# A change to a kernel

A Trainium2 kernel in raw Bass. Each change is traced through the code before it is run; then its result is given, and at the end why.

## The inputs

The reference program's inputs, by name, type and shape:

~~~text
x: float32 [4, 512, 512]
ctx_2048: float32 [4, 64, 512]
mask_BxS2_bk0: bool [4, 64]
L0_attn_Wq: float32 [2048, 512]
L0_attn_Wk: float32 [512, 512]
L0_attn_Wv: float32 [512, 512]
L0_attn_Wo: float32 [512, 2048]
L0_ffn_router_weight: float32 [8, 512]
L0_ffn_router_bias: float32 [8]
L0_ffn_gate_up_proj: float32 [8, 512, 1024]
L0_ffn_gate_up_proj_bias: float32 [8, 1024]
L0_ffn_down_proj: float32 [8, 512, 512]
L0_ffn_down_proj_bias: float32 [8, 512]
~~~

## The kernel

This version passes the check below. Parts that the changes do not touch are left out, as marked.

~~~python
from contextlib import ExitStack
import numpy as np
import concourse.bass as bass
from concourse import mybir
F32 = mybir.dt.float32
F32R = mybir.dt.float32r
U32 = mybir.dt.uint32
U8 = mybir.dt.uint8
ALU = mybir.AluOpType
ACT = mybir.ActivationFunctionType
AX = mybir.AxisListType
P = 128
B, L, D = 4, 512, 512
T = B * L
TT = T // P
DC = D // P
HQ, HKV, HD = 32, 8, 64
G = HQ // HKV
QB = L // P
MEM = 64
E, I = 8, 512
IB = I // P
EPS = 1e-5
NEG = -3.0e38
MASKED = -1e30
ALPHA, LIMIT = 1.702, 7.0
GROUPS = HKV
HEADS = B * G
PASSES = ((0, 0), (0, 1), (1, 0))
P_AT = [0, P, 3 * P, 6 * P]
P_LEN = 10 * P
PT_ZERO = 4 * P
PT_AT = [0, 5 * P, 9 * P, 8 * P]
PT_LEN = 12 * P
UNITS = [[(0, 0), (0, 1), (0, 2), (0, 3)], [(1, 1), (1, 2), (1, 3), (3, 3)], [(2, 2), (2, 3)]]
UNIT_PT = [0, PT_AT[1], PT_AT[2]]
def wait(eng, sem, value):
    if isinstance(value, int) and value <= 0:
        return
    eng.wait_ge(sem, value)
def ln_stats(nc, dve, s, pre, t, src, stats, mv, var_eps):
    k = t % 2
    nc.vector.bn_stats(stats[:, k, :], src).then_inc(s[pre + "stat_done"], 1)
    dve.wait_ge(s[pre + "stat_done"], t + 1)
    wait(dve, s[pre + "norm_done"], t - 1)
    nc.vector.bn_aggr(mv[:, k, :], stats[:, k, :]).then_inc(s[pre + "aggr_done"], 1)
    dve.wait_ge(s[pre + "aggr_done"], t + 1)
    nc.vector.tensor_scalar(var_eps[:, k:k + 1], mv[:, k, 1:2], EPS, None, ALU.add).then_inc(s[pre + "eps_done"], 1)
def ln_rstd(nc, pool, s, pre, t, var_eps, half, rstd):
    k = t % 2
    pool.wait_ge(s[pre + "eps_done"], t + 1)
    nc.gpsimd.tensor_tensor(rstd[:, k:k + 1], var_eps[:, k:k + 1], half[:, :], ALU.pow).then_inc(s[pre + "rstd_done"], 1)
def ln_norm(nc, dve, s, pre, t, src, dst, mv, rstd):
    k = t % 2
    dve.wait_ge(s[pre + "rstd_done"], t + 1)
    nc.vector.tensor_scalar(dst, src, mv[:, k, 0:1], rstd[:, k:k + 1], ALU.subtract, ALU.mult).then_inc(s[pre + "norm_done"], 1)
def decoder_layer(nc, x, ctx, mem_mask, wq, wk, wv, wo, router_w, router_b, gu_w, gu_b, down_w, down_b,
                  cos_t, sin_t, causal_t, ident_t, iota_t, out):
    stack = ExitStack()
    with stack:
        def sb(name, shape, dt=F32):
            return stack.enter_context(nc.sbuf_tensor(name, shape, dt))
        def sem(name):
            return stack.enter_context(nc.semaphore(name))
        x_res = sb("x_res", [P, TT, D])
        xn = [sb("xn_hi", [P, DC, T], F32R), sb("xn_lo", [P, DC, T], F32R)]
        ident = sb("ident", [P, P])
        stats = sb("stats", [P, 2, 6])
        mv = sb("mv", [P, 2, 2])
        var_eps = sb("var_eps", [P, 2])
        half = sb("half", [P, 1])
        rstd = sb("rstd", [P, 2])
        bank = [stack.enter_context(nc.psum_tensor(f"bank{i}", [P, 512], F32)) for i in range(8)]
# ... lines 74 to 76 left out
        def sa(name, shape, dt=F32):
            return attn.enter_context(nc.sbuf_tensor(name, shape, dt))
# ... lines 79 to 101 left out
        ln_out = probs
        S_BANK, T_BANK, O_BANK, PJ_BANK, WO_BANK = bank[0:3], bank[3:5], bank[5], bank[6], bank[7]
# ... lines 104 to 110 left out
        def settled(eng):
            eng.nop(nofuse=True)
# ... lines 113 to 243 left out
        def act_split(dst, src, sem_):
            nc.scalar.activation(dst, src, ACT.Copy).then_inc(sem_, 1)
# ... lines 246 to 329 left out
        def dve_lo(dst, src, hi, sem_):
            nc.vector.tensor_tensor(dst, src, hi.bitcast(F32), ALU.subtract).then_inc(sem_, 1)
# ... lines 332 to 466 left out
        with nc.Block() as block:
# ... lines 468 to 535 left out
            def _(dve):
# ... lines 537 to 543 left out
                for t in range(TT + 1):
# ... lines 545 to 547 left out
                    if t >= 1:
                        wait(dve, s["lnt_done"], t - 2)
                        ln_norm(nc, dve, s, "", t - 1, x_res[:, t - 1, :], ln_out[:, (t - 1) % 2, 0:D], mv, rstd)
# ... lines 551 to 574 left out
            def _(pool):
                nc.gpsimd.memset(half[:, :], -0.5).then_inc(s["half_done"], 1)
                pool.wait_ge(s["half_done"], 1)
                for t in range(TT):
                    ln_rstd(nc, pool, s, "", t, var_eps, half, rstd)
# ... lines 580 to 593 left out
        def st(name, shape, dt=F32):
            return stack.enter_context(nc.sbuf_tensor(name, shape, dt))
        ctx_raw = st("ctx_raw", [P, B, D])
        ctx_hi = st("ctx_hi", [P, B, D], F32R)
        ctx_lo = st("ctx_lo", [P, B, D], F32R)
        ctx_t = st("ctx_t", [P, B, DC, MEM])
        mask_u8 = st("mask_u8", [P, B * MEM], U8)
        mask_f = st("mask_f", [P, B, MEM])
        mask_scale = st("mask_scale", [P, B, MEM])
        mask_add = st("mask_add", [P, B, MEM])
        valid = st("valid", [P, B])
        ln_t = st("ln_t", [P, 2, D])
        ln_h = st("ln_h", [P, 2, D])
        xt = st("xt", [P, DC, P])
        mv_h = st("mv_h", [P, 2, 2])
        var_eps_h = st("var_eps_h", [P, 2])
        rstd_h = st("rstd_h", [P, 2])
        stats_h = st("stats_h", [P, 2, 6])
        m_sc = st("m_sc", [P, MEM])
        m_neg = st("m_neg", [P, 3])
        m_inv = st("m_inv", [P, 2])
        a_st = st("a_st", [P, P], F32R)
        rw_raw = st("rw_raw", [E, D])
        rw_t = st("rw_t", [P, DC, 2 * E], F32R)
        rb = st("rb", [P, E])
        iota = st("iota", [P, E])
        logits = st("logits", [P, 2, E])
        top = st("top", [P, 8])
        top_at = st("top_at", [P, 8], U32)
        top_f = st("top_f", [P, 2])
        gate2 = st("gate2", [P, 6])
        pick = st("pick", [P, 2, E])
        share = st("share", [P, TT, E])
# ... lines 627 to 629 left out
        gu_raw = st("gu_raw", [P, 2, DC, 2 * P])
# ... lines 631 to 634 left out
        bias = st("bias", [P, 2, 2])
# ... lines 636 to 640 left out
        for pre in ("m_", "h_"):
            names2 += [pre + e for e in ("stat_done", "aggr_done", "eps_done", "rstd_done", "norm_done")]
        names2 += ["mem_in", "mask_in", "rw_in", "small_in", "bd_in", "ctx_hi_done", "ctx_lo_done", "ctx_tr", "ctx_t_done",
# ... lines 644 to 647 left out
                   "share_e_done",
# ... lines 649 to 651 left out
        UNITS_E = E * IB
        STEPS = IB * B
        def pe_setup2(pe):
            pe.wait_ge(z["mem_in"], 32)
            for b in range(B):
                for c in range(DC):
                    last = nc.tensor.transpose(bank[b % 2][:, 2 * P * (b // 2) + c * MEM:2 * P * (b // 2) + (c + 1) * MEM],
                                               ctx_raw[0:MEM, b, c * P:(c + 1) * P], ident[0:MEM, 0:MEM])
            last.then_inc(z["ctx_tr"], 1)
            pe.wait_ge(z["rw_in"], 16)
            for c in range(DC):
                last = nc.tensor.transpose(bank[2][:, c * E:(c + 1) * E], rw_raw[:, c * P:(c + 1) * P], ident[0:E, 0:E])
            last.then_inc(z["rw_tr"], 1)
        M_TR, M_SC, A_TR, A_OUT, H_TR, H_LOG, S_TR, S_OUT = bank
        def pe_a(pe, t):
            b = t // QB
            pe.wait_ge(z["m_norm_done"], t + 1)
            wait(pe, z["mt_done"], t)
            for c in range(DC):
                last = nc.tensor.transpose(M_TR[:, c * P:(c + 1) * P], ln_t[:, t % 2, c * P:(c + 1) * P], ident[:, :])
            last.then_inc(z["mt_tr"], 1)
            pe.wait_ge(z["mt_done"], t + 1)
            wait(pe, z["m1"], t)
            for c in range(DC):
                last = nc.tensor.matmul(M_SC[:, 0:MEM], xt[:, c, :], ctx_t[:, b, c, :], start=(c == 0), stop=(c == DC - 1))
            last.then_inc(z["msc_done"], 1)
        def pe_b(pe, t):
            b = t // QB
            pe.wait_ge(z["mexp_done"], t + 1)
            wait(pe, z["at_lo"], t)
            nc.tensor.transpose(A_TR[0:MEM, 0:P], m_sc[:, :], ident[:, :]).then_inc(z["at_tr"], 1)
            pe.wait_ge(z["at_lo"], t + 1)
            wait(pe, z["x_mem"], t)
            nc.tensor.matmul(A_OUT[:, :], a_st[:, :], ctx_hi[:, b, :], start=True, stop=False)
            nc.tensor.matmul(A_OUT[:, :], a_st[:, :], ctx_lo[:, b, :], start=False, stop=True).then_inc(z["read_done"], 1)
        def pe_c(pe, t):
            pe.wait_ge(z["h_norm_done"], t + 1)
            wait(pe, z["ht_lo"], t)
            for c in range(DC):
                last = nc.tensor.transpose(H_TR[:, c * P:(c + 1) * P], ln_h[:, t % 2, c * P:(c + 1) * P], ident[:, :])
            last.then_inc(z["ht_tr"], 1)
            pe.wait_ge(z["ht_lo"], t + 1)
            wait(pe, z["l2"], t)
            for a in range(2):
                for c in range(DC):
                    last = nc.tensor.matmul(H_LOG[:, 0:2 * E], xn[a][:, c, t * P:(t + 1) * P], rw_t[:, c, :],
                                            start=(a == 0 and c == 0), stop=(a == 1 and c == DC - 1))
            last.then_inc(z["log_done"], 1)
        def pe_d(pe, t):
            pe.wait_ge(z["share_done"], t + 1)
            wait(pe, z["st_done"], t)
            nc.tensor.transpose(S_TR[0:E, 0:P], share[:, t, :], ident[:, :]).then_inc(z["st_tr"], 1)
            pe.wait_ge(z["st_done"], t + 1)
            wait(pe, z["x_bias"], t)
            nc.tensor.matmul(S_OUT[:, :], share_t[:, :], down_bias[:, :], start=True, stop=True).then_inc(z["bias_mm"], 1)
        def act_a(act, t):
            act.wait_ge(z["mt_tr"], t + 1)
            wait(act, z["msc_done"], t)
            nc.scalar.activation(xt[:, :, :], M_TR[:, :].rearrange("p (c n) -> p c n", c=DC), ACT.Copy).then_inc(z["mt_done"], 1)
        def act_b(act, t):
            act.wait_ge(z["m3"], t + 1)
            nc.scalar.activation(m_sc[:, :], m_sc[:, :], ACT.Exp, bias=m_neg[:, 1:2], accum_out=m_neg[:, 2:3]).then_inc(z["mexp_done"], 1)
            act.wait_ge(z["at_tr"], t + 1)
            wait(act, z["read_done"], t)
            act_split(a_st[0:MEM, :], A_TR[0:MEM, 0:P], z["at_hi"])
        def act_c(act, t):
            act.wait_ge(z["ht_tr"], t + 1)
            act_split(xn[0][:, :, t * P:(t + 1) * P], H_TR[:, :].rearrange("p (c n) -> p c n", c=DC), z["ht_hi"])
            act.wait_ge(z["diff_done"], t + 1)
            nc.scalar.activation(gate2[:, 1:2], gate2[:, 0:1], ACT.Exp).then_inc(z["gexp_done"], 1)
        def act_d(act, t):
            act.wait_ge(z["st_tr"], t + 1)
            wait(act, z["bias_mm"], t)
            nc.scalar.activation(share_t[:, :], S_TR[0:E, 0:P], ACT.Copy).then_inc(z["st_done"], 1)
        def dve_b1(dve, t):
            b = t // QB
            dve.wait_ge(z["msc_done"], t + 1)
            wait(dve, z["at_tr"], t)
            nc.vector.tensor_tensor(m_sc[:, :], M_SC[:, 0:MEM], mask_scale[:, b, :], ALU.mult).then_inc(z["m1"], 1)
            dve.wait_ge(z["m1"], t + 1)
            nc.vector.tensor_tensor_reduce(out=m_sc[:, :], in0=m_sc[:, :], in1=mask_add[:, b, :], scale=1.0, scalar=NEG,
                                           op0=ALU.add, op1=ALU.max, accum_out=m_neg[:, 0:1]).then_inc(z["m2"], 1)
            dve.wait_ge(z["m2"], t + 1)
            nc.vector.tensor_scalar(m_neg[:, 1:2], m_neg[:, 0:1], -1.0, None, ALU.mult).then_inc(z["m3"], 1)
        def dve_b2(dve, t):
            b = t // QB
            dve.wait_ge(z["mexp_done"], t + 1)
            nc.vector.reciprocal(m_inv[:, 0:1], m_neg[:, 2:3]).then_inc(z["msum_inv"], 1)
            dve.wait_ge(z["msum_inv"], t + 1)
            nc.vector.tensor_tensor(m_inv[:, 1:2], m_inv[:, 0:1], valid[:, b:b + 1], ALU.mult).then_inc(z["m_inv_done"], 1)
            dve.wait_ge(z["at_hi"], t + 1)
            nc.vector.tensor_tensor(a_st[MEM:P, :], A_TR[0:MEM, 0:P], a_st[0:MEM, :].bitcast(F32), ALU.subtract).then_inc(z["at_lo"], 1)
        def dve_b3(dve, t):
            dve.wait_ge(z["read_done"], t + 1)
            dve.wait_ge(z["m_inv_done"], t + 1)
            nc.vector.scalar_tensor_tensor(out=x_res[:, t, :], in0=A_OUT[:, :], scalar=m_inv[:, 1:2], in1=x_res[:, t, :],
                                           op0=ALU.mult, op1=ALU.add).then_inc(z["x_mem"], 1)
        def dve_c1(dve, t):
            dve.wait_ge(z["ht_hi"], t + 1)
            dve_lo(xn[1][:, :, t * P:(t + 1) * P], H_TR[:, :].rearrange("p (c n) -> p c n", c=DC), xn[0][:, :, t * P:(t + 1) * P], z["ht_lo"])
        def dve_c2(dve, t):
            dve.wait_ge(z["log_done"], t + 1)
            nc.vector.tensor_tensor(logits[:, 0, :], H_LOG[:, 0:E], rb[:, :], ALU.add).then_inc(z["l1"], 1)
            dve.wait_ge(z["l1"], t + 1)
            nc.vector.tensor_tensor(logits[:, 1, :], H_LOG[:, E:2 * E], logits[:, 0, :], ALU.add).then_inc(z["l2"], 1)
            dve.wait_ge(z["l2"], t + 1)
            nc.vector.max(top[:, :], logits[:, 1, :]).then_inc(z["top_done"], 1)
            dve.wait_ge(z["top_done"], t + 1)
            nc.vector.tensor_tensor(gate2[:, 0:1], top[:, 1:2], top[:, 0:1], ALU.subtract).then_inc(z["diff_done"], 1)
            nc.vector.max_index(top_at[:, :], top[:, :], logits[:, 1, :]).then_inc(z["topi_done"], 1)
            dve.wait_ge(z["topi_done"], t + 1)
            nc.vector.tensor_copy(top_f[:, :], top_at[:, 0:2]).then_inc(z["topf_done"], 1)
            dve.wait_ge(z["gexp_done"], t + 1)
            nc.vector.tensor_scalar(gate2[:, 2:3], gate2[:, 1:2], 1.0, None, ALU.add).then_inc(z["g1"], 1)
            dve.wait_ge(z["g1"], t + 1)
            nc.vector.reciprocal(gate2[:, 3:4], gate2[:, 2:3]).then_inc(z["g2"], 1)
            dve.wait_ge(z["g2"], t + 1)
            nc.vector.tensor_tensor(gate2[:, 4:5], gate2[:, 3:4], gate2[:, 1:2], ALU.mult).then_inc(z["g3"], 1)
            dve.wait_ge(z["topf_done"], t + 1)
            dve.wait_ge(z["g3"], t + 1)
            for k in range(2):
                nc.vector.tensor_scalar(pick[:, k, :], iota[:, :], top_f[:, k:k + 1], gate2[:, 3 + k:4 + k], ALU.is_equal, ALU.mult).then_inc(z["p1"], 1)
            dve.wait_ge(z["p1"], 2 * t + 2)
            nc.vector.tensor_tensor(share[:, t, :], pick[:, 0, :], pick[:, 1, :], ALU.add).then_inc(z["share_done"], 1)
        def dve_d(dve, t):
            dve.wait_ge(z["bias_mm"], t + 1)
            nc.vector.tensor_tensor(x_res[:, t, :], S_OUT[:, :], x_res[:, t, :], ALU.add).then_inc(z["x_bias"], 1)
# ... lines 779 to 792 left out
        def act_weights(act, e, ib):
            k, u = ib % 2, IB * e + ib
            act.wait_ge(z[f"gu_in{k}"], raw_in(ib, e))
            wait(act, z["dn_mm"], 4 * B * (u - 1))
            act_split(gu[0][:, k, :, :, :].rearrange("p c s i -> p c i s"), gu_raw[:, k, :, :].rearrange("p c (i s) -> p c i s", s=2), z["gu_hi_done"])
            act_split(dn[0][:, k, :], dn_raw[:, k, :], z["dn_hi_done"])
        def pool_weights(pool, e, ib):
            k, u = ib % 2, IB * e + ib
            pool.wait_ge(z[f"gu_in{k}"], raw_in(ib, e))
            pool.wait_ge(z["gu_hi_done"], u + 1)
            nc.gpsimd.tensor_tensor(gu[1][:, k, :, :, :].rearrange("p c s i -> p c i s"), gu_raw[:, k, :, :].rearrange("p c (i s) -> p c i s", s=2),
                                    gu[0][:, k, :, :, :].rearrange("p c s i -> p c i s").bitcast(F32), ALU.subtract).then_inc(z["gu_lo_done"], 1)
            pool.wait_ge(z["dn_hi_done"], u + 1)
            nc.gpsimd.tensor_tensor(dn[1][:, k, :], dn_raw[:, k, :], dn[0][:, k, :].bitcast(F32), ALU.subtract).then_inc(z["dn_lo_done"], 1)
# ... lines 807 to 874 left out
        def pe_expert(pe, e, final):
            for st_ in range(STEPS):
                if st_ + 1 < STEPS:
                    pe_gu(pe, e, st_ + 1)
                elif not final:
                    pe_gu(pe, e + 1, 0)
                pe_dn(pe, e, st_)
        def act_expert(act, e, final):
            for st_ in range(STEPS):
                if st_ + 1 < STEPS:
                    act_step(act, e, st_ + 1)
                elif not final:
                    act_step(act, e + 1, 0)
                if st_ % B == 1 and not (final and st_ // B == IB - 1):
                    act_weights(act, *next_unit(e, st_ // B))
        def dve_expert(dve, e, final):
            wait(dve, z["x_moe"], QB * STEPS * e)
            nc.vector.tensor_copy(share_e[:, :, :], share_of(e)).then_inc(z["share_e_done"], 1)
# ... lines 893 to 910 left out
        def pool_expert(pool, e, final):
            for ib in range(IB):
                if not (final and ib == IB - 1):
                    pool_weights(pool, *next_unit(e, ib))
        with nc.Block() as block:
            @block.sync
            def _(sp):
# ... lines 918 to 930 left out
                for b in range(B):
                    sp.wait_ge(z["x_moe"], QB * (E * STEPS - B + b + 1))
                    sp.dma_start(outr[:, b * QB:(b + 1) * QB, :], x_res[:, b * QB:(b + 1) * QB, :]).then_inc(z["out_done"], 16)
                sp.wait_ge(z["out_done"], 16 * B)
            @block.tensor
            def _(pe):
                pe_setup2(pe)
                pe.wait_ge(z["ctx_t_done"], 2)
                pe.wait_ge(z["ctx_lo_done"], 1)
                pe.wait_ge(z["rw_lo_done"], 1)
                pe.wait_ge(z["bd_in"], 16)
                for t in range(TT + 3):
                    if t < TT:
                        pe_a(pe, t)
                    if 1 <= t < TT + 1:
                        pe_b(pe, t - 1)
                    if 2 <= t < TT + 2:
                        pe_c(pe, t - 2)
                    if t >= 3:
                        pe_d(pe, t - 3)
                pe.wait_ge(z["x_bias"], TT)
                pe_gu(pe, 0, 0)
                pe_expert(pe, 0, False)
                with pe.Fori(1, E - 1) as e:
                    pe_expert(pe, e, False)
                pe_expert(pe, E - 1, True)
            @block.scalar
            def _(act):
                act.wait_ge(z["mem_in"], 32)
                act_split(ctx_hi[:, :, :], ctx_raw[:, :, :], z["ctx_hi_done"])
                act.wait_ge(z["ctx_tr"], 1)
                for k in range(2):
                    for half_ in range(2):
                        done = nc.scalar.activation(ctx_t[:, k + 2 * half_, :, :], bank[k][:, 2 * P * half_:2 * P * (half_ + 1)].rearrange("p (c m) -> p c m", c=DC), ACT.Copy)
                    done.then_inc(z["ctx_t_done"], 1)
                act.wait_ge(z["rw_tr"], 1)
                act_split(rw_t[:, :, 0:E], bank[2][:, 0:DC * E].rearrange("p (c e) -> p c e", c=DC), z["rw_hi_done"])
                for t in range(TT + 3):
                    if t < TT:
                        act_a(act, t)
                    if 1 <= t < TT + 1:
                        act_b(act, t - 1)
                    if 2 <= t < TT + 2:
                        act_c(act, t - 2)
                    if t >= 3:
                        act_d(act, t - 3)
                act_weights(act, 0, 0)
# ... lines 978 to 983 left out
            def _(dve):
                dve.wait_ge(z["mask_in"], 16)
                nc.vector.tensor_copy(mask_f[:, :, :], mask_u8[:, :].rearrange("p (b m) -> p b m", b=B)).then_inc(z["mask_f_done"], 1)
                dve.wait_ge(z["mask_f_done"], 1)
                nc.vector.tensor_scalar(mask_scale[:, :, :], mask_f[:, :, :], float(np.float32(1.0) / np.sqrt(np.float32(D))), None, ALU.mult).then_inc(z["mask_tab"], 1)
                nc.vector.tensor_scalar(mask_add[:, :, :], mask_f[:, :, :], -1.0, -MASKED, ALU.add, ALU.mult).then_inc(z["mask_tab"], 1)
                nc.vector.reduce_max(valid[:, :], mask_f[:, :, :], AX.X).then_inc(z["mask_tab"], 1)
                dve.wait_ge(z["ctx_hi_done"], 1)
                dve_lo(ctx_lo[:, :, :], ctx_raw[:, :, :], ctx_hi[:, :, :], z["ctx_lo_done"])
                dve.wait_ge(z["rw_hi_done"], 1)
                dve_lo(rw_t[:, :, E:2 * E], bank[2][:, 0:DC * E].rearrange("p (c e) -> p c e", c=DC), rw_t[:, :, 0:E], z["rw_lo_done"])
                dve.wait_ge(z["mask_tab"], 3)
                dve.wait_ge(z["small_in"], 32)
                for t in range(TT + 3):
                    a, b_, c_, d_ = t < TT, 1 <= t < TT + 1, 2 <= t < TT + 2, t >= 3
                    if a:
                        ln_stats(nc, dve, z, "m_", t, x_res[:, t, :], stats, mv, var_eps)
                    if c_:
                        ln_stats(nc, dve, z, "h_", t - 2, x_res[:, t - 2, :], stats_h, mv_h, var_eps_h)
                    if b_:
                        dve_b1(dve, t - 1)
                    if a:
                        wait(dve, z["mt_tr"], t - 1)
                        ln_norm(nc, dve, z, "m_", t, x_res[:, t, :], ln_t[:, t % 2, :], mv, rstd)
                    if c_:
                        wait(dve, z["ht_tr"], t - 3)
                        ln_norm(nc, dve, z, "h_", t - 2, x_res[:, t - 2, :], ln_h[:, t % 2, :], mv_h, rstd_h)
                    if b_:
                        dve_b2(dve, t - 1)
                    if c_:
                        dve_c1(dve, t - 2)
                    if b_:
                        dve_b3(dve, t - 1)
                        dve.wait_ge(z["x_mem"], t)
                    if c_:
                        dve_c2(dve, t - 2)
                    if d_:
                        dve_d(dve, t - 3)
                dve.wait_ge(z["share_done"], TT)
                dve_bias(dve, 0, 0)
                dve_gu(dve, 0, 0)
                dve_act(dve, 0, 0)
                dve_al(dve, 0, 0)
                dve_expert(dve, 0, False)
# ... lines 1028 to 1031 left out
            def _(pool):
                for t in range(TT + 2):
                    if t < TT:
                        ln_rstd(nc, pool, z, "m_", t, var_eps, half, rstd)
                    if t >= 2:
                        ln_rstd(nc, pool, z, "h_", t - 2, var_eps_h, half, rstd_h)
                pool_weights(pool, 0, 0)
                pool_expert(pool, 0, False)
                with pool.Fori(1, E - 1) as e:
                    pool_expert(pool, e, False)
                pool_expert(pool, E - 1, True)
_INS = ["x", "ctx_2048", "mask_BxS2_bk0", "L0_attn_Wq", "L0_attn_Wk", "L0_attn_Wv", "L0_attn_Wo",
# ... lines 1044 to 1053 left out
    iota = np.broadcast_to(np.arange(E, dtype=np.float32), (P, E)).copy()
    return {"cos": cos, "sin": sin, "causal": causal, "ident": np.eye(P, dtype=np.float32), "iota": iota}
def kernel(**inputs):
# ... lines 1057 to 1065 left out
    for name, a in arrays.items():
        args.append(nc.dram_tensor(name, a.shape, mybir.dt.from_np(a.dtype), kind="ExternalInput").ap())
    out = nc.dram_tensor("out", (B, L, D), F32, kind="ExternalOutput").ap()
# ... lines 1069 to 1072 left out
~~~

## The check

Each version is built for the chip and then run in the instruction-level simulator with its race detector on. The run must end, and the outputs must be finite and agree with the reference within bounds. A version can fail by a data race, a semaphore race, a deadlock, NaN or inf, wrong values, a read of memory that it has not written, or a refusal by the build. The simulator fills memory that was never written with NaN and refuses most reads of bytes that still belong to an earlier tile.

## Change 1, to the kernel above

~~~diff
--- before.py
+++ after.py
@@ -46,14 +46,12 @@
     nc.vector.bn_aggr(mv[:, k, :], stats[:, k, :]).then_inc(s[pre + "aggr_done"], 1)
     dve.wait_ge(s[pre + "aggr_done"], t + 1)
     nc.vector.tensor_scalar(var_eps[:, k:k + 1], mv[:, k, 1:2], EPS, None, ALU.add).then_inc(s[pre + "eps_done"], 1)
-def ln_rstd(nc, pool, s, pre, t, var_eps, half, rstd):
+def ln_norm(nc, pool, s, pre, t, src, dst, mv, var_eps, half, rstd):
     k = t % 2
     pool.wait_ge(s[pre + "eps_done"], t + 1)
     nc.gpsimd.tensor_tensor(rstd[:, k:k + 1], var_eps[:, k:k + 1], half[:, :], ALU.pow).then_inc(s[pre + "rstd_done"], 1)
-def ln_norm(nc, dve, s, pre, t, src, dst, mv, rstd):
-    k = t % 2
-    dve.wait_ge(s[pre + "rstd_done"], t + 1)
-    nc.vector.tensor_scalar(dst, src, mv[:, k, 0:1], rstd[:, k:k + 1], ALU.subtract, ALU.mult).then_inc(s[pre + "norm_done"], 1)
+    pool.wait_ge(s[pre + "rstd_done"], t + 1)
+    nc.gpsimd.tensor_scalar(dst, src, mv[:, k, 0:1], rstd[:, k:k + 1], ALU.subtract, ALU.mult).then_inc(s[pre + "norm_done"], 1)
 def decoder_layer(nc, x, ctx, mem_mask, wq, wk, wv, wo, router_w, router_b, gu_w, gu_b, down_w, down_b,
                   cos_t, sin_t, causal_t, ident_t, iota_t, out):
     stack = ExitStack()
@@ -545,9 +543,6 @@
                     if t < TT:
                         dve.wait_ge(s[f"x_in{t // QB}"], 16)
                         ln_stats(nc, dve, s, "", t, x_res[:, t, :], stats, mv, var_eps)
-                    if t >= 1:
-                        wait(dve, s["lnt_done"], t - 2)
-                        ln_norm(nc, dve, s, "", t - 1, x_res[:, t - 1, :], ln_out[:, (t - 1) % 2, 0:D], mv, rstd)
                     if t >= 3:
                         ln_lo(t - 3)
                     if t == 6:
@@ -576,7 +571,8 @@
                 nc.gpsimd.memset(half[:, :], -0.5).then_inc(s["half_done"], 1)
                 pool.wait_ge(s["half_done"], 1)
                 for t in range(TT):
-                    ln_rstd(nc, pool, s, "", t, var_eps, half, rstd)
+                    wait(pool, s["lnt_done"], t - 1)
+                    ln_norm(nc, pool, s, "", t, x_res[:, t, :], ln_out[:, t % 2, 0:D], mv, var_eps, half, rstd)
                 pool.wait_ge(s["const_in"], 48)
                 for r in range(3):
                     pool_rope(pool, 0, r, 0)
@@ -609,9 +605,9 @@
         var_eps_h = st("var_eps_h", [P, 2])
         rstd_h = st("rstd_h", [P, 2])
         stats_h = st("stats_h", [P, 2, 6])
-        m_sc = st("m_sc", [P, MEM])
-        m_neg = st("m_neg", [P, 3])
-        m_inv = st("m_inv", [P, 2])
+        m_sc = st("m_sc", [P, 2, MEM])
+        m_neg = st("m_neg", [P, 2, 3])
+        m_inv = st("m_inv", [P, 2, 2])
         a_st = st("a_st", [P, P], F32R)
         rw_raw = st("rw_raw", [E, D])
         rw_t = st("rw_t", [P, DC, 2 * E], F32R)
@@ -627,6 +623,7 @@
         share_e = st("share_e", [P, TT, 1])
         share_t = st("share_t", [E, P])
         down_bias = st("down_bias", [E, D])
+        bias_out = st("bias_out", [P, 2, D])
         gu_raw = st("gu_raw", [P, 2, DC, 2 * P])
         dn_raw = st("dn_raw", [P, 2, D])
         bias_raw = st("bias_raw", [P, 2, 2])
@@ -645,137 +642,178 @@
                    "mt_tr", "mt_done", "msc_done", "m1", "m2", "m3", "mexp_done", "msum_inv", "m_inv_done", "at_tr", "at_hi", "at_lo",
                    "read_done", "x_mem", "ht_tr", "ht_hi", "ht_lo", "log_done", "l1", "l2", "top_done", "topi_done", "diff_done",
                    "gexp_done", "g1", "g2", "g3", "topf_done", "p1", "share_done", "st_tr", "st_done", "bias_mm", "x_bias",
-                   "share_e_done",
+                   "share_e_done", "bias_out_done",
                    "gu_in0", "gu_in1", "gu_hi_done", "gu_lo_done", "dn_hi_done", "dn_lo_done", "bias_done", "gu_mm", "gate_done", "up_done",
                    "sig_done", "glu_done", "act_done", "ah_done", "al_done", "dn_mm", "x_moe", "out_done"]
         z = {name: sem("z_" + name) for name in names2}
         UNITS_E = E * IB
         STEPS = IB * B
-        def pe_setup2(pe):
+        M_TR, M_SC, A_TR, A_OUT, H_TR, H_LOG, S_TR, S_OUT = bank
+        def pe_setup(pe):
             pe.wait_ge(z["mem_in"], 32)
             for b in range(B):
                 for c in range(DC):
-                    last = nc.tensor.transpose(bank[b % 2][:, 2 * P * (b // 2) + c * MEM:2 * P * (b // 2) + (c + 1) * MEM],
-                                               ctx_raw[0:MEM, b, c * P:(c + 1) * P], ident[0:MEM, 0:MEM])
+                    at = 2 * P * (b // 2) + c * MEM
+                    last = nc.tensor.transpose((S_TR, S_OUT)[b % 2][:, at:at + MEM], ctx_raw[0:MEM, b, c * P:(c + 1) * P], ident[0:MEM, 0:MEM])
             last.then_inc(z["ctx_tr"], 1)
             pe.wait_ge(z["rw_in"], 16)
             for c in range(DC):
-                last = nc.tensor.transpose(bank[2][:, c * E:(c + 1) * E], rw_raw[:, c * P:(c + 1) * P], ident[0:E, 0:E])
+                last = nc.tensor.transpose(A_TR[:, c * E:(c + 1) * E], rw_raw[:, c * P:(c + 1) * P], ident[0:E, 0:E])
             last.then_inc(z["rw_tr"], 1)
-        M_TR, M_SC, A_TR, A_OUT, H_TR, H_LOG, S_TR, S_OUT = bank
-        def pe_a(pe, t):
-            b = t // QB
+        def pe_m_trans(pe, t):
             pe.wait_ge(z["m_norm_done"], t + 1)
             wait(pe, z["mt_done"], t)
             for c in range(DC):
                 last = nc.tensor.transpose(M_TR[:, c * P:(c + 1) * P], ln_t[:, t % 2, c * P:(c + 1) * P], ident[:, :])
             last.then_inc(z["mt_tr"], 1)
+        def pe_m_scores(pe, t):
+            if t == 0:
+                pe.wait_ge(z["ctx_t_done"], 2)
             pe.wait_ge(z["mt_done"], t + 1)
-            wait(pe, z["m1"], t)
+            wait(pe, z["m1"], t - 1)
             for c in range(DC):
-                last = nc.tensor.matmul(M_SC[:, 0:MEM], xt[:, c, :], ctx_t[:, b, c, :], start=(c == 0), stop=(c == DC - 1))
+                last = nc.tensor.matmul(M_SC[:, (t % 2) * MEM:(t % 2 + 1) * MEM], xt[:, c, :], ctx_t[:, t // QB, c, :], start=(c == 0), stop=(c == DC - 1))
             last.then_inc(z["msc_done"], 1)
-        def pe_b(pe, t):
-            b = t // QB
+        def pe_a_trans(pe, t):
+            if t == 0:
+                pe.wait_ge(z["rw_lo_done"], 1)
             pe.wait_ge(z["mexp_done"], t + 1)
             wait(pe, z["at_lo"], t)
-            nc.tensor.transpose(A_TR[0:MEM, 0:P], m_sc[:, :], ident[:, :]).then_inc(z["at_tr"], 1)
+            nc.tensor.transpose(A_TR[0:MEM, 0:P], m_sc[:, t % 2, :], ident[:, :]).then_inc(z["at_tr"], 1)
+        def pe_read(pe, t):
+            if t == 0:
+                pe.wait_ge(z["ctx_lo_done"], 1)
             pe.wait_ge(z["at_lo"], t + 1)
             wait(pe, z["x_mem"], t)
-            nc.tensor.matmul(A_OUT[:, :], a_st[:, :], ctx_hi[:, b, :], start=True, stop=False)
-            nc.tensor.matmul(A_OUT[:, :], a_st[:, :], ctx_lo[:, b, :], start=False, stop=True).then_inc(z["read_done"], 1)
-        def pe_c(pe, t):
+            nc.tensor.matmul(A_OUT[:, :], a_st[:, :], ctx_hi[:, t // QB, :], start=True, stop=False)
+            nc.tensor.matmul(A_OUT[:, :], a_st[:, :], ctx_lo[:, t // QB, :], start=False, stop=True).then_inc(z["read_done"], 1)
+        def pe_h_trans(pe, t):
             pe.wait_ge(z["h_norm_done"], t + 1)
             wait(pe, z["ht_lo"], t)
             for c in range(DC):
                 last = nc.tensor.transpose(H_TR[:, c * P:(c + 1) * P], ln_h[:, t % 2, c * P:(c + 1) * P], ident[:, :])
             last.then_inc(z["ht_tr"], 1)
+        def pe_logits(pe, t):
             pe.wait_ge(z["ht_lo"], t + 1)
-            wait(pe, z["l2"], t)
+            wait(pe, z["l2"], t - 1)
+            at = (t % 2) * 2 * E
             for a in range(2):
                 for c in range(DC):
-                    last = nc.tensor.matmul(H_LOG[:, 0:2 * E], xn[a][:, c, t * P:(t + 1) * P], rw_t[:, c, :],
+                    last = nc.tensor.matmul(H_LOG[:, at:at + 2 * E], xn[a][:, c, t * P:(t + 1) * P], rw_t[:, c, :],
                                             start=(a == 0 and c == 0), stop=(a == 1 and c == DC - 1))
             last.then_inc(z["log_done"], 1)
-        def pe_d(pe, t):
+        def pe_s_trans(pe, t):
+            if t == 0:
+                pe.wait_ge(z["ctx_t_done"], 2)
             pe.wait_ge(z["share_done"], t + 1)
             wait(pe, z["st_done"], t)
             nc.tensor.transpose(S_TR[0:E, 0:P], share[:, t, :], ident[:, :]).then_inc(z["st_tr"], 1)
+        def pe_bias(pe, t):
+            if t == 0:
+                pe.wait_ge(z["bd_in"], 16)
             pe.wait_ge(z["st_done"], t + 1)
-            wait(pe, z["x_bias"], t)
+            wait(pe, z["bias_out_done"], t)
             nc.tensor.matmul(S_OUT[:, :], share_t[:, :], down_bias[:, :], start=True, stop=True).then_inc(z["bias_mm"], 1)
-        def act_a(act, t):
+        def act_mt(act, t):
             act.wait_ge(z["mt_tr"], t + 1)
             wait(act, z["msc_done"], t)
             nc.scalar.activation(xt[:, :, :], M_TR[:, :].rearrange("p (c n) -> p c n", c=DC), ACT.Copy).then_inc(z["mt_done"], 1)
-        def act_b(act, t):
+        def act_m_exp(act, t):
             act.wait_ge(z["m3"], t + 1)
-            nc.scalar.activation(m_sc[:, :], m_sc[:, :], ACT.Exp, bias=m_neg[:, 1:2], accum_out=m_neg[:, 2:3]).then_inc(z["mexp_done"], 1)
+            k = t % 2
+            nc.scalar.activation(m_sc[:, k, :], m_sc[:, k, :], ACT.Exp, bias=m_neg[:, k, 1:2], accum_out=m_neg[:, k, 2:3]).then_inc(z["mexp_done"], 1)
+        def act_at(act, t):
             act.wait_ge(z["at_tr"], t + 1)
             wait(act, z["read_done"], t)
             act_split(a_st[0:MEM, :], A_TR[0:MEM, 0:P], z["at_hi"])
-        def act_c(act, t):
+        def act_ht(act, t):
             act.wait_ge(z["ht_tr"], t + 1)
             act_split(xn[0][:, :, t * P:(t + 1) * P], H_TR[:, :].rearrange("p (c n) -> p c n", c=DC), z["ht_hi"])
+        def act_gate_exp(act, t):
             act.wait_ge(z["diff_done"], t + 1)
             nc.scalar.activation(gate2[:, 1:2], gate2[:, 0:1], ACT.Exp).then_inc(z["gexp_done"], 1)
-        def act_d(act, t):
+        def act_share_t(act, t):
             act.wait_ge(z["st_tr"], t + 1)
             wait(act, z["bias_mm"], t)
             nc.scalar.activation(share_t[:, :], S_TR[0:E, 0:P], ACT.Copy).then_inc(z["st_done"], 1)
-        def dve_b1(dve, t):
-            b = t // QB
-            dve.wait_ge(z["msc_done"], t + 1)
-            wait(dve, z["at_tr"], t)
-            nc.vector.tensor_tensor(m_sc[:, :], M_SC[:, 0:MEM], mask_scale[:, b, :], ALU.mult).then_inc(z["m1"], 1)
-            dve.wait_ge(z["m1"], t + 1)
-            nc.vector.tensor_tensor_reduce(out=m_sc[:, :], in0=m_sc[:, :], in1=mask_add[:, b, :], scale=1.0, scalar=NEG,
-                                           op0=ALU.add, op1=ALU.max, accum_out=m_neg[:, 0:1]).then_inc(z["m2"], 1)
-            dve.wait_ge(z["m2"], t + 1)
-            nc.vector.tensor_scalar(m_neg[:, 1:2], m_neg[:, 0:1], -1.0, None, ALU.mult).then_inc(z["m3"], 1)
-        def dve_b2(dve, t):
-            b = t // QB
-            dve.wait_ge(z["mexp_done"], t + 1)
-            nc.vector.reciprocal(m_inv[:, 0:1], m_neg[:, 2:3]).then_inc(z["msum_inv"], 1)
-            dve.wait_ge(z["msum_inv"], t + 1)
-            nc.vector.tensor_tensor(m_inv[:, 1:2], m_inv[:, 0:1], valid[:, b:b + 1], ALU.mult).then_inc(z["m_inv_done"], 1)
+        def act_bias_out(act, t):
+            act.wait_ge(z["bias_mm"], t + 1)
+            wait(act, z["x_bias"], t - 1)
+            nc.scalar.activation(bias_out[:, t % 2, :], S_OUT[:, :], ACT.Copy).then_inc(z["bias_out_done"], 1)
+        def dve_scores_and_top(dve, tm, th):
+            m, h = tm is not None, th is not None
+            if h:
+                at = (th % 2) * 2 * E
+                dve.wait_ge(z["log_done"], th + 1)
+                nc.vector.tensor_tensor(logits[:, 0, :], H_LOG[:, at:at + E], rb[:, :], ALU.add).then_inc(z["l1"], 1)
+            if m:
+                b, k = tm // QB, tm % 2
+                dve.wait_ge(z["msc_done"], tm + 1)
+                wait(dve, z["at_tr"], tm - 1)
+                nc.vector.tensor_tensor(m_sc[:, k, :], M_SC[:, k * MEM:(k + 1) * MEM], mask_scale[:, b, :], ALU.mult).then_inc(z["m1"], 1)
+            if h:
+                dve.wait_ge(z["l1"], th + 1)
+                nc.vector.tensor_tensor(logits[:, 1, :], H_LOG[:, at + E:at + 2 * E], logits[:, 0, :], ALU.add).then_inc(z["l2"], 1)
+            if m:
+                dve.wait_ge(z["m1"], tm + 1)
+                nc.vector.tensor_tensor_reduce(out=m_sc[:, k, :], in0=m_sc[:, k, :], in1=mask_add[:, b, :], scale=1.0, scalar=NEG,
+                                               op0=ALU.add, op1=ALU.max, accum_out=m_neg[:, k, 0:1]).then_inc(z["m2"], 1)
+            if h:
+                dve.wait_ge(z["l2"], th + 1)
+                nc.vector.max(top[:, :], logits[:, 1, :]).then_inc(z["top_done"], 1)
+            if m:
+                dve.wait_ge(z["m2"], tm + 1)
+                nc.vector.tensor_scalar(m_neg[:, k, 1:2], m_neg[:, k, 0:1], -1.0, None, ALU.mult).then_inc(z["m3"], 1)
+            if h:
+                dve.wait_ge(z["top_done"], th + 1)
+                nc.vector.tensor_tensor(gate2[:, 0:1], top[:, 1:2], top[:, 0:1], ALU.subtract).then_inc(z["diff_done"], 1)
+                nc.vector.max_index(top_at[:, :], top[:, :], logits[:, 1, :]).then_inc(z["topi_done"], 1)
+        def dve_sum_and_shares(dve, tm, th):
+            m, h = tm is not None, th is not None
+            k = (tm or 0) % 2
+            if h:
+                dve.wait_ge(z["topi_done"], th + 1)
+                nc.vector.tensor_copy(top_f[:, :], top_at[:, 0:2]).then_inc(z["topf_done"], 1)
+                dve.wait_ge(z["gexp_done"], th + 1)
+                nc.vector.tensor_scalar(gate2[:, 2:3], gate2[:, 1:2], 1.0, None, ALU.add).then_inc(z["g1"], 1)
+            if m:
+                dve.wait_ge(z["mexp_done"], tm + 1)
+                wait(dve, z["x_mem"], tm - 1)
+                nc.vector.reciprocal(m_inv[:, k, 0:1], m_neg[:, k, 2:3]).then_inc(z["msum_inv"], 1)
+            if h:
+                dve.wait_ge(z["g1"], th + 1)
+                nc.vector.reciprocal(gate2[:, 3:4], gate2[:, 2:3]).then_inc(z["g2"], 1)
+            if m:
+                dve.wait_ge(z["msum_inv"], tm + 1)
+                nc.vector.tensor_tensor(m_inv[:, k, 1:2], m_inv[:, k, 0:1], valid[:, tm // QB:tm // QB + 1], ALU.mult).then_inc(z["m_inv_done"], 1)
+            if h:
+                dve.wait_ge(z["g2"], th + 1)
+                nc.vector.tensor_tensor(gate2[:, 4:5], gate2[:, 3:4], gate2[:, 1:2], ALU.mult).then_inc(z["g3"], 1)
+                dve.wait_ge(z["topf_done"], th + 1)
+                dve.wait_ge(z["g3"], th + 1)
+                for j in range(2):
+                    nc.vector.tensor_scalar(pick[:, j, :], iota[:, :], top_f[:, j:j + 1], gate2[:, 3 + j:4 + j], ALU.is_equal, ALU.mult).then_inc(z["p1"], 1)
+                dve.wait_ge(z["p1"], 2 * th + 2)
+                nc.vector.tensor_tensor(share[:, th, :], pick[:, 0, :], pick[:, 1, :], ALU.add).then_inc(z["share_done"], 1)
+        def dve_at(dve, t):
             dve.wait_ge(z["at_hi"], t + 1)
             nc.vector.tensor_tensor(a_st[MEM:P, :], A_TR[0:MEM, 0:P], a_st[0:MEM, :].bitcast(F32), ALU.subtract).then_inc(z["at_lo"], 1)
-        def dve_b3(dve, t):
+        def dve_ht(dve, t):
+            dve.wait_ge(z["ht_hi"], t + 1)
+            dve_lo(xn[1][:, :, t * P:(t + 1) * P], H_TR[:, :].rearrange("p (c n) -> p c n", c=DC), xn[0][:, :, t * P:(t + 1) * P], z["ht_lo"])
+        def dve_x_mem(dve, t):
             dve.wait_ge(z["read_done"], t + 1)
             dve.wait_ge(z["m_inv_done"], t + 1)
-            nc.vector.scalar_tensor_tensor(out=x_res[:, t, :], in0=A_OUT[:, :], scalar=m_inv[:, 1:2], in1=x_res[:, t, :],
+            nc.vector.scalar_tensor_tensor(out=x_res[:, t, :], in0=A_OUT[:, :], scalar=m_inv[:, t % 2, 1:2], in1=x_res[:, t, :],
                                            op0=ALU.mult, op1=ALU.add).then_inc(z["x_mem"], 1)
-        def dve_c1(dve, t):
-            dve.wait_ge(z["ht_hi"], t + 1)
-            dve_lo(xn[1][:, :, t * P:(t + 1) * P], H_TR[:, :].rearrange("p (c n) -> p c n", c=DC), xn[0][:, :, t * P:(t + 1) * P], z["ht_lo"])
-        def dve_c2(dve, t):
-            dve.wait_ge(z["log_done"], t + 1)
-            nc.vector.tensor_tensor(logits[:, 0, :], H_LOG[:, 0:E], rb[:, :], ALU.add).then_inc(z["l1"], 1)
-            dve.wait_ge(z["l1"], t + 1)
-            nc.vector.tensor_tensor(logits[:, 1, :], H_LOG[:, E:2 * E], logits[:, 0, :], ALU.add).then_inc(z["l2"], 1)
-            dve.wait_ge(z["l2"], t + 1)
-            nc.vector.max(top[:, :], logits[:, 1, :]).then_inc(z["top_done"], 1)
-            dve.wait_ge(z["top_done"], t + 1)
-            nc.vector.tensor_tensor(gate2[:, 0:1], top[:, 1:2], top[:, 0:1], ALU.subtract).then_inc(z["diff_done"], 1)
-            nc.vector.max_index(top_at[:, :], top[:, :], logits[:, 1, :]).then_inc(z["topi_done"], 1)
-            dve.wait_ge(z["topi_done"], t + 1)
-            nc.vector.tensor_copy(top_f[:, :], top_at[:, 0:2]).then_inc(z["topf_done"], 1)
-            dve.wait_ge(z["gexp_done"], t + 1)
-            nc.vector.tensor_scalar(gate2[:, 2:3], gate2[:, 1:2], 1.0, None, ALU.add).then_inc(z["g1"], 1)
-            dve.wait_ge(z["g1"], t + 1)
-            nc.vector.reciprocal(gate2[:, 3:4], gate2[:, 2:3]).then_inc(z["g2"], 1)
-            dve.wait_ge(z["g2"], t + 1)
-            nc.vector.tensor_tensor(gate2[:, 4:5], gate2[:, 3:4], gate2[:, 1:2], ALU.mult).then_inc(z["g3"], 1)
-            dve.wait_ge(z["topf_done"], t + 1)
-            dve.wait_ge(z["g3"], t + 1)
-            for k in range(2):
-                nc.vector.tensor_scalar(pick[:, k, :], iota[:, :], top_f[:, k:k + 1], gate2[:, 3 + k:4 + k], ALU.is_equal, ALU.mult).then_inc(z["p1"], 1)
-            dve.wait_ge(z["p1"], 2 * t + 2)
-            nc.vector.tensor_tensor(share[:, t, :], pick[:, 0, :], pick[:, 1, :], ALU.add).then_inc(z["share_done"], 1)
-        def dve_d(dve, t):
-            dve.wait_ge(z["bias_mm"], t + 1)
-            nc.vector.tensor_tensor(x_res[:, t, :], S_OUT[:, :], x_res[:, t, :], ALU.add).then_inc(z["x_bias"], 1)
+        def pool_bias(pool, t):
+            pool.wait_ge(z["bias_out_done"], t + 1)
+            nc.gpsimd.tensor_tensor(x_res[:, t, :], bias_out[:, t % 2, :], x_res[:, t, :], ALU.add).then_inc(z["x_bias"], 1)
+        M_AT, EXP_AT, READ_AT, ADD_AT, H_AT, TOP_AT, S_AT, B_AT = range(1, 9)
+        ROUNDS = TT + B_AT
+        def on(step, k, t_of):
+            if 0 <= k - t_of < TT:
+                step(k - t_of)
         def sp_weights(sp, e, ib):
             k, u = ib % 2, IB * e + ib
             wait(sp, z["gu_lo_done"], u - 1)
@@ -934,47 +972,49 @@
                 sp.wait_ge(z["out_done"], 16 * B)
             @block.tensor
             def _(pe):
-                pe_setup2(pe)
-                pe.wait_ge(z["ctx_t_done"], 2)
-                pe.wait_ge(z["ctx_lo_done"], 1)
-                pe.wait_ge(z["rw_lo_done"], 1)
-                pe.wait_ge(z["bd_in"], 16)
-                for t in range(TT + 3):
-                    if t < TT:
-                        pe_a(pe, t)
-                    if 1 <= t < TT + 1:
-                        pe_b(pe, t - 1)
-                    if 2 <= t < TT + 2:
-                        pe_c(pe, t - 2)
-                    if t >= 3:
-                        pe_d(pe, t - 3)
-                pe.wait_ge(z["x_bias"], TT)
-                pe_gu(pe, 0, 0)
+                for k in range(ROUNDS):
+                    on(lambda t: pe_m_trans(pe, t), k, M_AT)
+                    if k == M_AT:
+                        pe_setup(pe)
+                    on(lambda t: pe_a_trans(pe, t), k, READ_AT)
+                    on(lambda t: pe_h_trans(pe, t), k, H_AT)
+                    on(lambda t: pe_s_trans(pe, t), k, S_AT)
+                    on(lambda t: pe_m_scores(pe, t), k, M_AT)
+                    on(lambda t: pe_read(pe, t), k, READ_AT)
+                    if k == TT + READ_AT:
+                        pe.wait_ge(z["mt_done"], TT)
+                        pe.wait_ge(z["m1"], TT)
+                        pe_gu(pe, 0, 0)
+                    on(lambda t: pe_logits(pe, t), k, H_AT)
+                    on(lambda t: pe_bias(pe, t), k, S_AT)
+                pe.wait_ge(z["x_mem"], TT)
+                pe.wait_ge(z["l2"], TT)
+                pe.wait_ge(z["bias_out_done"], TT)
                 pe_expert(pe, 0, False)
                 with pe.Fori(1, E - 1) as e:
                     pe_expert(pe, e, False)
                 pe_expert(pe, E - 1, True)
             @block.scalar
             def _(act):
-                act.wait_ge(z["mem_in"], 32)
-                act_split(ctx_hi[:, :, :], ctx_raw[:, :, :], z["ctx_hi_done"])
-                act.wait_ge(z["ctx_tr"], 1)
-                for k in range(2):
-                    for half_ in range(2):
-                        done = nc.scalar.activation(ctx_t[:, k + 2 * half_, :, :], bank[k][:, 2 * P * half_:2 * P * (half_ + 1)].rearrange("p (c m) -> p c m", c=DC), ACT.Copy)
-                    done.then_inc(z["ctx_t_done"], 1)
-                act.wait_ge(z["rw_tr"], 1)
-                act_split(rw_t[:, :, 0:E], bank[2][:, 0:DC * E].rearrange("p (c e) -> p c e", c=DC), z["rw_hi_done"])
-                for t in range(TT + 3):
-                    if t < TT:
-                        act_a(act, t)
-                    if 1 <= t < TT + 1:
-                        act_b(act, t - 1)
-                    if 2 <= t < TT + 2:
-                        act_c(act, t - 2)
-                    if t >= 3:
-                        act_d(act, t - 3)
-                act_weights(act, 0, 0)
+                for k in range(ROUNDS + 1):
+                    on(lambda t: act_bias_out(act, t), k, B_AT)
+                    on(lambda t: act_mt(act, t), k, M_AT)
+                    if k == M_AT:
+                        act.wait_ge(z["ctx_tr"], 1)
+                        for j in range(2):
+                            for half_ in range(2):
+                                done = nc.scalar.activation(ctx_t[:, j + 2 * half_, :, :], (S_TR, S_OUT)[j][:, 2 * P * half_:2 * P * (half_ + 1)].rearrange("p (c m) -> p c m", c=DC), ACT.Copy)
+                            done.then_inc(z["ctx_t_done"], 1)
+                        act.wait_ge(z["rw_tr"], 1)
+                        act_split(rw_t[:, :, 0:E], A_TR[:, 0:DC * E].rearrange("p (c e) -> p c e", c=DC), z["rw_hi_done"])
+                        act_split(ctx_hi[:, :, :], ctx_raw[:, :, :], z["ctx_hi_done"])
+                    on(lambda t: act_at(act, t), k, READ_AT)
+                    on(lambda t: act_ht(act, t), k, H_AT)
+                    on(lambda t: act_m_exp(act, t), k, EXP_AT)
+                    on(lambda t: act_gate_exp(act, t), k, TOP_AT)
+                    on(lambda t: act_share_t(act, t), k, S_AT)
+                    if k == TT:
+                        act_weights(act, 0, 0)
                 act_step(act, 0, 0)
                 act_expert(act, 0, False)
                 with act.Fori(1, E - 1) as e:
@@ -982,60 +1022,55 @@
                 act_expert(act, E - 1, True)
             @block.vector
             def _(dve):
-                dve.wait_ge(z["mask_in"], 16)
-                nc.vector.tensor_copy(mask_f[:, :, :], mask_u8[:, :].rearrange("p (b m) -> p b m", b=B)).then_inc(z["mask_f_done"], 1)
-                dve.wait_ge(z["mask_f_done"], 1)
-                nc.vector.tensor_scalar(mask_scale[:, :, :], mask_f[:, :, :], float(np.float32(1.0) / np.sqrt(np.float32(D))), None, ALU.mult).then_inc(z["mask_tab"], 1)
-                nc.vector.tensor_scalar(mask_add[:, :, :], mask_f[:, :, :], -1.0, -MASKED, ALU.add, ALU.mult).then_inc(z["mask_tab"], 1)
-                nc.vector.reduce_max(valid[:, :], mask_f[:, :, :], AX.X).then_inc(z["mask_tab"], 1)
-                dve.wait_ge(z["ctx_hi_done"], 1)
-                dve_lo(ctx_lo[:, :, :], ctx_raw[:, :, :], ctx_hi[:, :, :], z["ctx_lo_done"])
-                dve.wait_ge(z["rw_hi_done"], 1)
-                dve_lo(rw_t[:, :, E:2 * E], bank[2][:, 0:DC * E].rearrange("p (c e) -> p c e", c=DC), rw_t[:, :, 0:E], z["rw_lo_done"])
-                dve.wait_ge(z["mask_tab"], 3)
-                dve.wait_ge(z["small_in"], 32)
-                for t in range(TT + 3):
-                    a, b_, c_, d_ = t < TT, 1 <= t < TT + 1, 2 <= t < TT + 2, t >= 3
-                    if a:
-                        ln_stats(nc, dve, z, "m_", t, x_res[:, t, :], stats, mv, var_eps)
-                    if c_:
-                        ln_stats(nc, dve, z, "h_", t - 2, x_res[:, t - 2, :], stats_h, mv_h, var_eps_h)
-                    if b_:
-                        dve_b1(dve, t - 1)
-                    if a:
-                        wait(dve, z["mt_tr"], t - 1)
-                        ln_norm(nc, dve, z, "m_", t, x_res[:, t, :], ln_t[:, t % 2, :], mv, rstd)
-                    if c_:
-                        wait(dve, z["ht_tr"], t - 3)
-                        ln_norm(nc, dve, z, "h_", t - 2, x_res[:, t - 2, :], ln_h[:, t % 2, :], mv_h, rstd_h)
-                    if b_:
-                        dve_b2(dve, t - 1)
-                    if c_:
-                        dve_c1(dve, t - 2)
-                    if b_:
-                        dve_b3(dve, t - 1)
-                        dve.wait_ge(z["x_mem"], t)
-                    if c_:
-                        dve_c2(dve, t - 2)
-                    if d_:
-                        dve_d(dve, t - 3)
+                def tile_in(k, t_of):
+                    return k - t_of if 0 <= k - t_of < TT else None
+                for k in range(ROUNDS):
+                    if k < TT:
+                        ln_stats(nc, dve, z, "m_", k, x_res[:, k, :], stats, mv, var_eps)
+                    if k == M_AT:
+                        dve.wait_ge(z["mask_in"], 16)
+                        nc.vector.tensor_copy(mask_f[:, :, :], mask_u8[:, :].rearrange("p (b m) -> p b m", b=B)).then_inc(z["mask_f_done"], 1)
+                        dve.wait_ge(z["mask_f_done"], 1)
+                        nc.vector.tensor_scalar(mask_scale[:, :, :], mask_f[:, :, :], float(np.float32(1.0) / np.sqrt(np.float32(D))), None, ALU.mult).then_inc(z["mask_tab"], 1)
+                        nc.vector.tensor_scalar(mask_add[:, :, :], mask_f[:, :, :], -1.0, -MASKED, ALU.add, ALU.mult).then_inc(z["mask_tab"], 1)
+                        nc.vector.reduce_max(valid[:, :], mask_f[:, :, :], AX.X).then_inc(z["mask_tab"], 1)
+                        dve.wait_ge(z["rw_hi_done"], 1)
+                        dve_lo(rw_t[:, :, E:2 * E], A_TR[:, 0:DC * E].rearrange("p (c e) -> p c e", c=DC), rw_t[:, :, 0:E], z["rw_lo_done"])
+                        dve.wait_ge(z["ctx_hi_done"], 1)
+                        dve_lo(ctx_lo[:, :, :], ctx_raw[:, :, :], ctx_hi[:, :, :], z["ctx_lo_done"])
+                        dve.wait_ge(z["mask_tab"], 3)
+                        dve.wait_ge(z["small_in"], 32)
+                    on(lambda t: dve_x_mem(dve, t), k, ADD_AT)
+                    if 0 <= k - ADD_AT < TT:
+                        dve.wait_ge(z["x_mem"], k - ADD_AT + 1)
+                        ln_stats(nc, dve, z, "h_", k - ADD_AT, x_res[:, k - ADD_AT, :], stats_h, mv_h, var_eps_h)
+                    dve_scores_and_top(dve, tile_in(k, EXP_AT), tile_in(k, TOP_AT))
+                    on(lambda t: dve_at(dve, t), k, READ_AT)
+                    on(lambda t: dve_ht(dve, t), k, H_AT)
+                    dve_sum_and_shares(dve, tile_in(k, EXP_AT), tile_in(k, TOP_AT))
                 dve.wait_ge(z["share_done"], TT)
                 dve_bias(dve, 0, 0)
                 dve_gu(dve, 0, 0)
                 dve_act(dve, 0, 0)
                 dve_al(dve, 0, 0)
+                dve.wait_ge(z["x_bias"], TT)
                 dve_expert(dve, 0, False)
                 with dve.Fori(1, E - 1) as e:
                     dve_expert(dve, e, False)
                 dve_expert(dve, E - 1, True)
             @block.gpsimd
             def _(pool):
-                for t in range(TT + 2):
-                    if t < TT:
-                        ln_rstd(nc, pool, z, "m_", t, var_eps, half, rstd)
-                    if t >= 2:
-                        ln_rstd(nc, pool, z, "h_", t - 2, var_eps_h, half, rstd_h)
-                pool_weights(pool, 0, 0)
+                for k in range(ROUNDS + 1):
+                    if k < TT:
+                        wait(pool, z["mt_tr"], k - 1)
+                        ln_norm(nc, pool, z, "m_", k, x_res[:, k, :], ln_t[:, k % 2, :], mv, var_eps, half, rstd)
+                    t = k - ADD_AT
+                    if 0 <= t < TT:
+                        wait(pool, z["ht_tr"], t - 1)
+                        ln_norm(nc, pool, z, "h_", t, x_res[:, t, :], ln_h[:, t % 2, :], mv_h, var_eps_h, half, rstd_h)
+                    on(lambda t: pool_bias(pool, t), k, B_AT)
+                    if k == TT:
+                        pool_weights(pool, 0, 0)
                 pool_expert(pool, 0, False)
                 with pool.Fori(1, E - 1) as e:
                     pool_expert(pool, e, False)
~~~

### Trace

1. The diff, in order.
   - `ln_rstd` and `ln_norm` merge into one function on gpsimd (`rstd`, `mv`, `dst`).
   - The first block's norm moves to gpsimd, with `lnt_done` waits.
   - `m_sc`, `m_neg` and `m_inv` gain two slots. `bias_out` [P, 2, D] and `bias_out_done` are new.
   - Setup transposes move to S_TR, S_OUT and A_TR.
   - PE, ACT and DVE steps are split. M_SC and H_LOG are each cut into two column ranges of one bank.
   - The bias addition goes S_OUT, ACT, `bias_out`, gpsimd, `x_res`.
   - Engine loops become `ROUNDS` = 16 + 8 = 24, with offsets 1 to 8. `pe_gu(pe, 0, 0)` moves to round 19, and the weight splits to round 16.

2. First-block norm. Formerly tile t-1 waited for `lnt_done` t-2; now tile t waits for t-1, the same relation. Can `rstd[k]` be overwritten early? The gpsimd write for t needs `eps_done` t+1. DVE reaches that only after `wait(dve, s[pre + "norm_done"], t - 1)`, so norm t-2 has read both `rstd` and `mv`. The gpsimd read of `x_res` follows the DMA through DVE's `x_in` wait and `eps_done`. `half` is written and waited for first. The operands are SBUF, so the rule that GpSimd cannot reach PSUM is kept. `ln_lo` and `pe_ln` bodies are partly unseen.

3. Second-block norm. For tile 0 no wait precedes `ln_t[:, 0]`. For tile 8, `mt_tr` >= 7 says transpose 6, the previous user of slot 0, is complete. Tile 15 needs `mt_tr` >= 14, covering tile 13. The `h_` path has the same arithmetic, and its `x_res` tile is complete because DVE waits `x_mem` t+1 before `ln_stats`. These slots are safe.

4. Does the round order hang? Round 1: PE transposes tile 0 and then does setup; ACT does `act_mt(0)`, `ctx_t`, `rw` hi, `ctx` hi; DVE waits for `rw_hi_done` and then `ctx_hi_done`. PE's `pe_m_scores(0)` needs `ctx_t_done` 2, which ACT gives without DVE.
   Round 10: PE transposes tiles 9, 7, 5 and 3 using round 9 results. DVE's score step takes `msc_done` for tile 8, from PE round 9, and `at_tr` >= 7, tile 6, also round 9. ACT's `act_at(7)` needs `at_tr` of tile 7, issued before PE's later waits. `act_m_exp(8)` needs this round's `m3`, before DVE's `dve_at`. DVE's sum step then takes `mexp_done` 9.
   At the end, `act_bias_out(15)` is in round 23 and the matching gpsimd addition too. The printed waits form no cycle.

5. Setup banks. S_TR and S_OUT hold the context transposes, and ACT reads them after `ctx_tr`. `pe_s_trans(0)` waits for `ctx_t_done` 2 before rewriting, which also covers S_OUT's later matmul. A_TR is reread by DVE until `rw_lo_done`, for which `pe_a_trans(0)` waits. The `ctx_lo`, `down_bias`, mask and `iota` waits are all present before first use.

6. Slots in SBUF. `m_sc` tile 8 follows transpose of tile 6 by `at_tr` >= 7. `m_inv` tile 8 waits for `x_mem` >= 7. `m_neg` of tile 6 has been read by ACT and the reciprocal, both waited for by DVE. `bias_out` tile 8 waits for `x_bias` >= 7, so tile 6 has been added. `gate2` remains single: DVE waits for `gexp_done` before its next tile's difference.

7. H_LOG: do PE writes and DVE reads share the bank at once? Logits 5 in round 10 only require `wait(pe, z["l2"], t - 1)`, which is 4 and says tile 3 was read. DVE reads tile 4 in round 10. However, `pe_logits(5)` also waits `ht_lo` 6. DVE issues `dve_ht(5)` after `dve_scores_and_top`, where it has waited for `l2` of tile 4 to complete. That wait separates the two accesses, first trip included.

8. M_SC gets the same question. PE writes `M_SC[:, (t % 2) * MEM:(t % 2 + 1) * MEM]` after `wait(pe, z["m1"], t - 1)`. For t = 1 this wait is empty. In PE round 2, the other conditions are `mt_done` 2 and the PE order. DVE round 2 reads tile 0 from columns 0 to 63 after `msc_done` 1 and signals `m1` 1. PE writes tile 1 into columns 64 to 127 of the same bank1, all four quadrants.
   Does anything order them indirectly? `mt_done` 2 comes from ACT round 2 on `mt_tr` 2, which comes from gpsimd's norm of tile 1 and DVE's `ln_stats` in round 1. None comes after DVE's round 2 read.
   In round 10 the write of tile 9 has `m1` >= 8, which covers tile 7, while DVE reads tile 8. The preceding PE transposes wait for `mexp_done` 8, `at_lo` 7, `h_norm_done` 6 and `share_done` 4. Those DVE results are from round 9 or earlier; the norm of tile 5 was taken in DVE's round 9. `at_lo` 8 is waited for only by `pe_read(7)`, after `pe_m_scores(9)`. The last pair, tile 15 written against tile 14 read, is alike.
   The columns differ, so no data byte is shared. The Trainium skill's PSUM page says a TensorE write and a VectorE access collide in one bank × quadrant even at disjoint columns. The replaced wait, `m1` >= t, excluded this.

9. Could `start=True` on the new half lose the old half's values? The PSUM page says the flag clears status bits, not data, and the earlier group is complete. The collision is the fault here, not accumulation.

10. Handover. At round 19 PE waits for `mt_done` 16 and `m1` 16 before `pe_gu(0, 0)`; its bank choice is left out. Before `pe_expert` it also waits for `x_mem`, `l2` and `bias_out_done`, and earlier steps waited for `at_lo`, `ht_lo` and `st_done`. DVE waits `x_bias` TT before `dve_expert`. The space total cannot be formed from the printed lines; `bias_out` adds 4 KiB per partition.

11. Weighing: steps 2 to 7 and 10 show no printed fault. Step 8 leaves a PE write and a DVE read of bank1 unordered in every round from 2 to 16. The forecast is a PSUM bank conflict, first possible at tile 1 against tile 0. The remaining doubt is whether the detector reports disjoint columns of one bank under the schedule it sees.

Verdict before the run: it fails with a data race (chance of passing: 34 in 100).

### Result

The version failed with a data race.

~~~text
PsumBankConflict: PSUM bank conflict (core 0): DVE READ(bank1) and the earlier PE WRITE(bank1) both use PSUM bank 1, partitions 0-31, and nothing orders them: the earlier instruction is PE instruction #5636 and engine DVE is only synchronized with PE instructions through #5628.
Prior Instruction I-8369 :  PE Matmult out=[dt.float32@bank1_set+64:[[512, 128], [1, 64]]] in=[dt.float32@ctx_t_set+192:[[1024, 128], [1, 64]], dt.float32@xt_set+384:[[512, 128], [1, 128]]] start_tensor_calc=False stop_tensor_calc=True tile_size=(128, 128) tile_position=(0, 0)  update:S[z_msc_done]++1
Current Instruction I-12062 : DVE TensorTensor wait:S[z_msc_done]>=1 out=[dt.float32@m_sc_set:[[128, 128], [1, 64]]] in=[dt.float32@bank1_set:[[512, 128], [1, 64]], dt.float32@mask_scale_set:[[256, 128], [1, 64]]] op=AluOpType.mult  update:S[z_m1]++1
~~~

## Trying a fix

Step 8 found it: PE #5636 writes tile 1 at `bank1_set+64` while DVE, synchronized through #5628, reads tile 0 from bank1. `wait(pe, z["m1"], t - 1)` permits this. The write needs `m1` >= t; the other split bank, H_LOG, is already covered through `ht_lo`.

~~~diff
--- before.py
+++ after.py
@@ -671,5 +671,5 @@
                 pe.wait_ge(z["ctx_t_done"], 2)
             pe.wait_ge(z["mt_done"], t + 1)
-            wait(pe, z["m1"], t - 1)
+            wait(pe, z["m1"], t)
             for c in range(DC):
                 last = nc.tensor.matmul(M_SC[:, (t % 2) * MEM:(t % 2 + 1) * MEM], xt[:, c, :], ctx_t[:, t // QB, c, :], start=(c == 0), stop=(c == DC - 1))
~~~

Tile t is now written only after DVE has finished reading tile t-1. The new risk is a deadlock, but DVE reads that tile in the same round before `dve_at` and `dve_ht`, and its inputs come from earlier PE rounds. The setup round also ends without the new wait. No memory is added. The remaining doubt is the bank choice in the left-out `pe_gu` and other handover lines, which the first fault may have hidden. Chance of passing: 86 in 100.

The patched version passed the check.

The pass confirms the cause: with PE held to `m1` >= t, no bank conflict or deadlock remains in this check, though the patched version was not run on a chip. The patch cures the fault itself. It gives up the overlap of PE's score write of tile t with DVE's read of tile t-1, so the two column ranges of `M_SC` no longer buy that overlap. Keeping it would take two banks, and all eight are already named.

## Why change 1 failed

The deciding rule comes from the Trainium skill's PSUM page: two engines may not use one bank × quadrant at once, even at disjoint columns. Before change 1, PE's wait for `m1` >= t kept every score write behind DVE's read of the tile before. On a chip the fault would do harm if the two accesses overlapped in time: the page gives error 1004 and mostly wrong data for a colliding read (not run).

The trace in hindsight. The forecast was right, and step 8 decided it. The result settles step 11's doubt about disjoint columns. Step 3 has one false phrase: "For tile 0 no wait precedes". Only the `mt_tr` wait is empty there; `ln_norm` still waits for `eps_done` >= 1 and `rstd_done` >= 1. Its finding stands. Step 1 gives the engine loops 24 rounds, which is true of PE and DVE only: the loops of ACT and gpsimd are `range(ROUNDS + 1)`, 25. Step 1 also says that the setup transposes move to A_TR: only the context ones move, to S_TR and S_OUT, while the router ones were already on `bank[2]`, which is A_TR. Step 8 is wrong to call its four waits "DVE results" and to put the norm of tile 5 on DVE: `mexp_done` comes from ACT and `h_norm_done` from gpsimd, and of that norm DVE's round 9 gives only the `ln_stats`. All four still rest on DVE's round 9 or earlier, so its conclusion holds. Step 7's closing of H_LOG holds by the code: `dve_ht(t)` follows the wait for `l2` of tile t-1. The patched version keeps H_LOG's loosened wait and passes, which agrees. Step 10 left `pe_gu`'s banks open, and step 5's `iota` closure rests on left-out loads; the pass shows no fault at either, in this check.

To carry over. When a PSUM tile is double-buffered by columns inside one bank and the writer's wait is loosened by one trip, check that another wait still orders PE's write after the other engine's read of that bank, because disjoint columns do not separate them.
